# A change to a kernel

A Trainium2 kernel in Tile for eight cores. Each change is traced through the code before it is run; then its result is given, and at the end why.

## The reference

~~~python
import numpy as np
import jax
import jax.numpy as jnp
def _softmax(x, axis=-1):
    return jax.nn.softmax(x, axis=axis)
def _gelu(x):
    return jax.nn.gelu(x, approximate=True)
def _silu(x):
    return jax.nn.silu(x)
def _sigmoid(x):
    return jax.nn.sigmoid(x)
def _layernorm(x, axis=-1, eps=1e-05):
    m = jnp.mean(x, axis=axis, keepdims=True)
    v = jnp.var(x, axis=axis, keepdims=True)
    return (x - m) / jnp.sqrt(v + eps)
def _scatter_add(tgt, idx, src, axis=0):
    return tgt.at[idx].add(src)
def _segment_sum(src, seg, n):
    return jax.ops.segment_sum(src, seg, n)
kernel_name = 'mk_adj_resnorm_d1_adj_r2_bd391c'
def setup_float32(seed: int=0):
    np.random.seed(seed)
    _w = jnp.asarray
    def _rec_inputs():
        import jax
        import jax.numpy as jnp
        _gk = jax.random.key(0)
        x = -0.0004039 + 1 * jax.random.normal(jax.random.fold_in(_gk, 1), (64, 128, 384), jnp.float32)
        _w = (1.0 + jnp.arange(128, dtype=jnp.float32)) ** (-0.5)
        _w = _w / _w.mean()
        _pij = jnp.clip(0.125 * _w[:, None] * _w[None, :], 0.0, 1.0)
        _a = jax.random.uniform(jax.random.fold_in(_gk, 2), (64, 128, 128)) < _pij
        _af = _a.astype(jnp.float32)
        adj = _af
        return (x, adj)
    x, adj = _rec_inputs()
    def _L0_gnn_setup():
        import jax, jax.numpy as jnp
        import numpy as np
        B, S, H, L = (32, 256, 384, 2)
        def _layer_norm(z, a, b, eps=0.001):
            mu = jnp.mean(z, axis=-1, keepdims=True)
            sigma = jnp.std(z, axis=-1, keepdims=True, ddof=1)
            return (z - mu) / (sigma + eps) * a + b
        key = jax.random.key(0)
        ks = jax.random.split(key, 6)
        hidden_state = jax.random.normal(ks[0], (B, S, H), dtype=jnp.float32)
        adjacency_matrix = (jax.random.uniform(ks[1], (B, S, S)) < 0.2).astype(jnp.float32)
        W_left = 0.05 * jax.random.normal(ks[2], (L, H, H), dtype=jnp.float32)
        W_right = 0.05 * jax.random.normal(ks[3], (L, H, H), dtype=jnp.float32)
        W_lin = 0.05 * jax.random.normal(ks[4], (L, H, H), dtype=jnp.float32)
        b_lin = jnp.zeros((L, H), dtype=jnp.float32)
        ln_a = jnp.ones((L, H), dtype=jnp.float32)
        ln_b = jnp.zeros((L, H), dtype=jnp.float32)
        return {'hidden_state': hidden_state, 'adjacency_matrix': adjacency_matrix, 'W_left': W_left, 'W_right': W_right, 'W_lin': W_lin, 'b_lin': b_lin, 'ln_a': ln_a, 'ln_b': ln_b}
    _L0_gnn_all = _L0_gnn_setup()
    _L0_gnn_in = {k: v for k, v in _L0_gnn_all.items() if k in ('W_left', 'W_right', 'W_lin', 'b_lin', 'ln_a', 'ln_b')}
    del _L0_gnn_all
    return {'x': x, 'adj': adj, 'L0_gnn_W_left': _L0_gnn_in['W_left'], 'L0_gnn_W_right': _L0_gnn_in['W_right'], 'L0_gnn_W_lin': _L0_gnn_in['W_lin'], 'L0_gnn_b_lin': _L0_gnn_in['b_lin'], 'L0_gnn_ln_a': _L0_gnn_in['ln_a'], 'L0_gnn_ln_b': _L0_gnn_in['ln_b']}
def reference_float32(x, adj, L0_gnn_W_left, L0_gnn_W_right, L0_gnn_W_lin, L0_gnn_b_lin, L0_gnn_ln_a, L0_gnn_ln_b):
    import jax
    import jax.numpy as jnp
    def _L0_gnn_ref(hidden_state, adjacency_matrix, W_left, W_right, W_lin, b_lin, ln_a, ln_b):
        import jax, jax.numpy as jnp
        import numpy as np
        B, S, H, L = (32, 256, 384, 2)
        def _layer_norm(z, a, b, eps=0.001):
            mu = jnp.mean(z, axis=-1, keepdims=True)
            sigma = jnp.std(z, axis=-1, keepdims=True, ddof=1)
            return (z - mu) / (sigma + eps) * a + b
        temper = float(np.sqrt(H))
        adj = adjacency_matrix
        adj_tri = jnp.triu(adj, k=1)
        diag_mask = jnp.triu(adj, k=0) - adj_tri
        h = hidden_state
        for l in range(L):
            m_left = jnp.einsum('bsh,oh->bso', h, W_left[l])
            m_right = jnp.einsum('bsh,oh->bso', h, W_right[l])
            u_left = jnp.einsum('bih,bjh->bij', h, m_left) / temper
            u_right = jnp.einsum('bih,bjh->bij', h, m_right) / temper
            u = u_left * adj_tri + u_left * diag_mask + u_right * jnp.swapaxes(adj_tri, 1, 2)
            delta_exp_u = jnp.exp(u) * adj
            attention = delta_exp_u / (jnp.sum(delta_exp_u, axis=2, keepdims=True) + 1e-10)
            h_lin = jnp.einsum('bsh,oh->bso', h, W_lin[l]) + b_lin[l]
            ctx = jnp.matmul(attention, h_lin)
            h = jax.nn.relu(_layer_norm(ctx, ln_a[l], ln_b[l]))
        return h
    x = _layernorm(x + _L0_gnn_ref(x, adj, L0_gnn_W_left, L0_gnn_W_right, L0_gnn_W_lin, L0_gnn_b_lin, L0_gnn_ln_a, L0_gnn_ln_b), axis=-1)
    return x
_drawn_inputs = setup_float32
def setup_float32(seed=0):
    import zlib
    import numpy as np
    out = dict(_drawn_inputs(seed))
    spreads = {'L0_gnn_b_lin': (0.0, 0.1), 'L0_gnn_ln_a': (1.0, 0.2), 'L0_gnn_ln_b': (0.0, 0.1)}
    factors = {}
    for name, (base, spread) in spreads.items():
        noise = np.random.default_rng([zlib.crc32(name.encode()), seed]).standard_normal(out[name].shape)
        drawn = base * np.exp(spread * noise) if base else spread * noise
        out[name] = jnp.asarray(drawn.astype(out[name].dtype))
    for name, factor in factors.items():
        out[name] = (out[name] * factor).astype(out[name].dtype)
    return out
def setup_inputs():
    return {k: jnp.asarray(v).astype(jnp.bfloat16) for k, v in setup_float32(0).items()}
def reference(**inputs):
    out = reference_float32(**{k: v.astype(jnp.float32) for k, v in inputs.items()})
    return jax.tree.map(lambda v: v.astype(jnp.bfloat16), out)
~~~

## The kernel

This version passes the check below. Lines that stand in the diff are not repeated here, as marked.

~~~python
from concourse import bass, mybir
from concourse.libnrt import (
    PhysicalAddress,
    get_dma_mask_from_physical,
    logical_to_physical_core_id,
)
# ... lines 7 to 12 stand in the diff
S = 128
# ... lines 14 to 52 stand in the diff
        adjin = ins["adj"][:, :, :].rearrange("b s h -> s b h")
        nc.vector.memset(zeros[:], 0.0)
        nc.sync.dma_start(out=xt[0][:], in_=xin[:, 0:2, :])
        nc.scalar.dma_start(out=wl[0][:], in_=wview("L0_gnn_W_left", 0))
# ... lines 57 to 68 stand in the diff
        nc.sync.dma_start(out=wn[1][:], in_=wview("L0_gnn_W_lin", 1))
        nc.gpsimd.dma_start(out=blin[1][:], in_=ins["L0_gnn_b_lin"][1, :].partition_broadcast(S))
        nc.gpsimd.dma_start(out=ab1[:, 0, :], in_=ins["L0_gnn_ln_a"][1, :].partition_broadcast(S))
# ... lines 72 to 263 stand in the diff
                    if rank == 0:
                        inc = 0
                        for r in range(1, 8):
                            src = logical_to_physical_core_id(first + r, 0)
# ... lines 268 to 274 stand in the diff
                            )
# ... lines 276 to 296 stand in the diff
~~~

## The check

Each version is built for the chip and then run in the instruction-level simulator with its race detector on. The run must end, and the outputs must be finite and agree with the reference within bounds. A version can fail by a data race, a semaphore race, a deadlock, NaN or inf, wrong values, a read of memory that it has not written, or a refusal by the build. The simulator fills memory that was never written with NaN and refuses most reads of bytes that still belong to an earlier tile. Tile gives a tile its slot at its first write; tiles of one tag take their slots in the order in which the code first writes them, while other ready work may be reordered; a deadlock over slots is found when the kernel is built. The race detector takes semaphore waits and drains, with what follows from them, as order. Queue order serves between TensorE's matmuls and transposes, except in the row-tile case below; on another engine it does not order a compute instruction's write after an earlier compute instruction's read, whatever the distance. It also counts as data races, when nothing orders them, two engines on one PSUM bank and 32-partition quadrant, reads included; two matmuls from different row tiles of one tiling mode into one bank and quadrant; and two Pool instructions in which different Q7 cores both read or both write the same 16 partitions, the cores being counted from each operand's start partition. A wait on an engine's compute instruction covers its earlier compute instructions. Most reads of SBUF or PSUM bytes last written under another tensor's name are refused, padding included.

## Change 1, to the kernel above

~~~diff
--- before.py
+++ after.py
@@ -7,6 +7,7 @@
 from concourse.masks import make_identity
 AF = mybir.ActivationFunctionType
 OP = mybir.AluOpType
+ET = mybir.EngineType
 F32 = mybir.dt.float32
 BF = mybir.dt.bfloat16
 H = 384
@@ -14,39 +15,103 @@
 B = 8
 KC = 3
 NP = B // 2
+JOBS = ((0, 0), (0, 1), (0, 2), (1, 0), (0, 3), (1, 1), (1, 2), (1, 3))
+HOP = 0.2
 def input_shard_spec():
     cores = ("core_a", "core_b", "hbm")
     return {"x": (cores, None, None), "adj": (cores, None, None)}
+class Bank:
+    def __init__(self):
+        self.left = 0
+        self.slot = None
+        self.end = 0.0
+class Step:
+    def __init__(self, eng, cost, fn, deps, banks, prio, at):
+        self.eng, self.cost, self.fn = eng, cost, fn
+        self.deps, self.banks, self.prio, self.at = deps, banks, prio, at
+        self.end = None
+class Plan:
+    def __init__(self, banks):
+        self.steps = []
+        self.prio = 0
+        self.nbanks = banks
+    def add(self, eng, cost, fn, deps=(), banks=(), at=0.0):
+        s = Step(eng, cost, fn, [d for d in deps if d is not None], list(banks), (self.prio, len(self.steps)), at)
+        for b in s.banks:
+            b.left += 1
+        self.steps.append(s)
+        return s
+    def order(self):
+        free = {}
+        slots = [0.0] * self.nbanks
+        todo = list(self.steps)
+        done = []
+        while todo:
+            cand = {}
+            open_slots = [(t, i) for i, t in enumerate(slots) if t is not None]
+            for s in todo:
+                if any(d.end is None for d in s.deps):
+                    continue
+                est = max(free.get(s.eng, 0.0), s.at)
+                for d in s.deps:
+                    est = max(est, d.end + (0.05 if d.eng == s.eng else HOP))
+                need = [b for b in s.banks if b.slot is None]
+                if need:
+                    if not open_slots:
+                        continue
+                    est = max(est, min(open_slots)[0] + HOP)
+                cand.setdefault(s.eng, []).append((est, s))
+            best = None
+            for eng, lst in cand.items():
+                t0 = min(e for e, _ in lst)
+                e, s = min(((e, s) for e, s in lst if e <= t0 + 0.1), key=lambda v: v[1].prio)
+                if best is None or e < best[0]:
+                    best = (e, s)
+            e, s = best
+            for b in s.banks:
+                if b.slot is None:
+                    t, i = min((t, i) for i, t in enumerate(slots) if t is not None)
+                    b.slot = i
+                    slots[i] = None
+            s.end = e + s.cost
+            free[s.eng] = s.end
+            for b in s.banks:
+                b.left -= 1
+                b.end = max(b.end, s.end)
+                if b.left == 0:
+                    slots[b.slot] = b.end
+            todo.remove(s)
+            done.append(s)
+        return done
 def kernel(tc, ins, outs):
     nc = tc.nc
     out = outs[0]
     temper = float(H) ** 0.5
+    PE, ACT, DVE, POOL, SEND = "pe", "act", "dve", "pool", "send"
     with (
         tc.tile_pool(name="const", bufs=1) as const,
-        tc.tile_pool(name="work", bufs=2) as work,
-        tc.tile_pool(name="small", bufs=4) as small,
         tc.tile_pool(name="ps", bufs=1, space=bass.MemoryType.PSUM) as ps,
     ):
-        nc.scalar.preload_act_table_set("natural_log_exp_and_others")
-        recv = const.tile([S, 8, B, H], BF, name="recv")
-        xt = [const.tile([S, 2, H], BF, name=f"xt{g}") for g in range(NP)]
-        adj = const.tile([S, B, S], BF, name="adj")
-        adjT = [const.tile([S, 2, S], BF, name=f"adjT{g}") for g in range(NP)]
-        mlr = [const.tile([S, 2, 2, S], BF, name=f"mlr{g}") for g in range(NP)]
-        wl = [const.tile([S, KC, H], BF, name=f"wl{l}") for l in range(2)]
-        wr = [const.tile([S, KC, H], BF, name=f"wr{l}") for l in range(2)]
-        wn = [const.tile([S, KC, H], BF, name=f"wn{l}") for l in range(2)]
-        wT = [const.tile([S, KC, H], BF, name=f"wT{l}") for l in range(2)]
-        blin = [const.tile([S, H], BF, name=f"blin{l}") for l in range(2)]
-        ab1 = const.tile([S, 2, H], BF, name="ab1")
-        ab0 = const.tile([6, S], BF, name="ab0")
-        ab0T = const.tile([S, 6], F32, name="ab0T")
-        ident = const.tile([S, S], BF, name="ident")
-        zeros = const.tile([S, 4 * S], BF, name="zeros")
-        tiny = const.tile([S, 1], F32, name="tiny")
-        eps5 = const.tile([S, 1], F32, name="eps5")
-        def pst(shape, dt, tag, bufs):
-            return ps.tile(shape, dt, name=tag, tag=tag, bufs=bufs)
+        def sb(shape, dt, name):
+            return const.tile(shape, dt, name=name)
+        recv = sb([S, 8, B, H], BF, "recv")
+        xt = [sb([S, 2, H], BF, f"xt{g}") for g in range(NP)]
+        adj = [sb([S, 4, S], BF, f"adj{g}") for g in range(2)]
+        adjT = [sb([S, 2, S], BF, f"adjT{g}") for g in range(NP)]
+        mlr = [sb([S, 2, 2, S], BF, f"mlr{g}") for g in range(NP)]
+        wl = [sb([S, KC, H], BF, f"wl{l}") for l in range(2)]
+        wr = [sb([S, KC, H], BF, f"wr{l}") for l in range(2)]
+        wn = [sb([S, KC, H], BF, f"wn{l}") for l in range(2)]
+        wT = [sb([S, KC, H], BF, f"wT{l}") for l in range(2)]
+        blin = [sb([S, H], BF, f"blin{l}") for l in range(2)]
+        ab1 = sb([S, 2, H], BF, "ab1")
+        ab0 = sb([6, S], BF, "ab0")
+        ab0T = sb([S, 6], F32, "ab0T")
+        ident = sb([S, S], BF, "ident")
+        zeros = sb([S, 4 * S], BF, "zeros")
+        tiny = sb([S, 1], F32, "tiny")
+        eps5 = sb([S, 1], F32, "eps5")
+        bank = [ps.tile([S, 4 * S], F32, name=f"bank{i}", tag=f"bank{i}") for i in range(8)]
         def wview(name, l):
             return ins[name][l, :, :].rearrange("(k p) h -> p k h", p=S)
         xin = ins["x"][:, :, :].rearrange("b s h -> s b h")
@@ -57,12 +122,14 @@
         nc.sync.dma_start(out=wr[0][:], in_=wview("L0_gnn_W_right", 0))
         make_identity(nc, ident[:])
         nc.scalar.dma_start(out=wn[0][:], in_=wview("L0_gnn_W_lin", 0))
-        nc.sync.dma_start(out=adj[:], in_=adjin)
+        nc.sync.dma_start(out=xt[1][:], in_=xin[:, 2:4, :])
+        nc.sync.dma_start(out=adj[0][:], in_=adjin[:, 0:4, :])
         nc.gpsimd.dma_start(out=blin[0][:], in_=ins["L0_gnn_b_lin"][0, :].partition_broadcast(S))
-        nc.sync.dma_start(out=xt[1][:], in_=xin[:, 2:4, :])
+        nc.scalar.preload_act_table_set("natural_log_exp_and_others")
         nc.gpsimd.dma_start(out=ab0[0:3, :], in_=ins["L0_gnn_ln_a"][0, :].rearrange("(k p) -> k p", p=S))
         nc.gpsimd.dma_start(out=ab0[3:6, :], in_=ins["L0_gnn_ln_b"][0, :].rearrange("(k p) -> k p", p=S))
         nc.sync.dma_start(out=xt[2][:], in_=xin[:, 4:6, :])
+        nc.sync.dma_start(out=adj[1][:], in_=adjin[:, 4:8, :])
         nc.sync.dma_start(out=xt[3][:], in_=xin[:, 6:8, :])
         nc.sync.dma_start(out=wl[1][:], in_=wview("L0_gnn_W_left", 1))
         nc.sync.dma_start(out=wr[1][:], in_=wview("L0_gnn_W_right", 1))
@@ -72,192 +139,397 @@
         nc.gpsimd.dma_start(out=ab1[:, 1, :], in_=ins["L0_gnn_ln_b"][1, :].partition_broadcast(S))
         nc.gpsimd.memset(tiny[:], 1e-36)
         nc.gpsimd.memset(eps5[:], 1e-5)
-        warm = pst([S, 4 * S], F32, "q", 2)
-        for _ in range(8):
-            nc.tensor.matmul(out=warm[:], lhsT=zeros[:, 0:S], rhs=zeros[:], start=True, stop=True)
-        def small_t(w):
-            return small.tile([S, w], F32, name=f"s{w}", tag=f"s{w}", bufs=16)
-        def evac(eng, dst, src):
-            if eng is nc.scalar:
-                nc.scalar.copy(dst, src)
+        plan = Plan(8)
+        add = plan.add
+        def f32v(b, w):
+            return bank[b.slot][:, 0:w]
+        def bfv(b, w):
+            return bank[b.slot][:].bitcast(BF)[:, 0:w]
+        def load(at):
+            return add("dma", 0.0, lambda: None, at=at)
+        d_x = [load(t) for t in (3.2, 6.6, 8.6, 10.0)]
+        d_wl0, d_wr0, d_wn0 = load(4.1), load(5.0), load(6.0)
+        d_adj = [load(7.6), load(9.4)]
+        d_blin0, d_ab0 = load(7.8), load(8.2)
+        d_wl1, d_wr1, d_wn1 = load(11.0), load(12.0), load(13.0)
+        d_blin1, d_ab1 = load(12.0), load(12.5)
+        def warm():
+            b = Bank()
+            for _ in range(8):
+                add(
+                    PE,
+                    0.427,
+                    lambda: nc.tensor.matmul(
+                        out=f32v(b, 512), lhsT=zeros[:, 0:S], rhs=zeros[:], start=True, stop=True
+                    ),
+                    banks=[b],
+                )
+        def transpose_all(pairs):
+            for o, i in pairs:
+                nc.tensor.transpose(out=o, in_=i, identity=ident[:])
+        def copy(eng, o, i):
+            if eng == ACT:
+                nc.scalar.copy(o, i)
             else:
-                eng.tensor_copy(dst, src)
-        def prep_w(l):
+                nc.vector.tensor_copy(o, i)
+        s_wT = {}
+        def prep_w(l, dma, engs):
+            deps = []
             for c in range(KC):
-                pt = pst([S, H], BF, "tp", 1)
+                b = Bank()
+                p = add(
+                    PE,
+                    0.2,
+                    lambda b=b, c=c: transpose_all(
+                        [
+                            (bfv(b, H)[:, k * S : (k + 1) * S], wn[l][:, k, c * S : (c + 1) * S])
+                            for k in range(KC)
+                        ]
+                    ),
+                    deps=[dma],
+                    banks=[b],
+                )
+                deps.append(
+                    add(
+                        engs[c],
+                        0.27 if engs[c] == DVE else 0.4,
+                        lambda b=b, c=c: copy(engs[c], wT[l][:, c, :], bfv(b, H)),
+                        deps=[p],
+                        banks=[b],
+                    )
+                )
+            s_wT[l] = deps
+        s_ab0 = [None]
+        def prep_ab0():
+            b = Bank()
+            def tr():
+                nc.tensor.transpose(out=bfv(b, 6), in_=ab0[:], identity=ident[0:6, 0:6])
+            p = add(PE, 0.05, tr, deps=[d_ab0], banks=[b])
+            s_ab0[0] = add(DVE, 0.07, lambda: nc.vector.tensor_copy(ab0T[:], bfv(b, 6)), deps=[p], banks=[b])
+        s_adjT, s_mlr = {}, {}
+        def prep_adj(g):
+            b = Bank()
+            src = adj[g // 2]
+            o = 2 * (g % 2)
+            p = add(
+                PE,
+                0.14,
+                lambda: transpose_all([(bfv(b, 256)[:, i * S : (i + 1) * S], src[:, o + i, :]) for i in range(2)]),
+                deps=[d_adj[g // 2]],
+                banks=[b],
+            )
+            c = add(
+                DVE,
+                0.2,
+                lambda: nc.vector.tensor_copy(adjT[g][:], bfv(b, 256).rearrange("p (n s) -> p n s", s=S)),
+                deps=[p],
+                banks=[b],
+            )
+            def sel(dst, src_, cmp, fj, cm):
+                nc.gpsimd.affine_select(
+                    out=dst, in_=src_, pattern=[[0, 2], [fj, S]], compare_op=cmp, fill=0.0, base=0, channel_multiplier=cm
+                )
+            m1 = add(
+                POOL,
+                0.36,
+                lambda: sel(mlr[g][:, :, 1, :], src[:, o : o + 2, :], OP.is_gt, 1, -1),
+                deps=[d_adj[g // 2]],
+            )
+            m0 = add(POOL, 0.36, lambda: sel(mlr[g][:, :, 0, :], adjT[g][:], OP.is_ge, -1, 1), deps=[c])
+            s_adjT[g] = c
+            s_mlr[g] = [m0, m1]
+        def attention(l, g, hT, hdeps, wdeps):
+            tag = f"{l}{g}"
+            q = sb([S, KC, 2, 2, S], BF, "q" + tag)
+            hl = sb([S, 2, H + 1], BF, "hl" + tag)
+            t = sb([S, 2, 2, S], F32, "t" + tag)
+            u = sb([S, 2, S], F32, "u" + tag)
+            e = sb([S, 2, S], BF, "e" + tag)
+            em = sb([S, 2, S], BF, "em" + tag)
+            add(POOL, 0.05, lambda: nc.gpsimd.memset(hl[:, :, H : H + 1], 1.0))
+            def qmm(b, c, side):
+                w = (wl, wr)[side][l]
                 for k in range(KC):
-                    nc.tensor.transpose(
-                        out=pt[:, k * S : (k + 1) * S],
-                        in_=wn[l][:, k, c * S : (c + 1) * S],
-                        identity=ident[:],
-                    )
-                evac(nc.vector, wT[l][:, c, :], pt[:])
-        def prep_ab0():
-            pt = pst([S, 6], BF, "tp", 1)
-            nc.tensor.transpose(out=pt[:], in_=ab0[:], identity=ident[0:6, 0:6])
-            nc.vector.tensor_copy(ab0T[:], pt[:])
-        def prep_adj(g):
-            pt = pst([S, 2, S], BF, "tp", 1)
+                    nc.tensor.matmul(
+                        out=f32v(b, 512)[:, side * 256 : side * 256 + 256],
+                        lhsT=w[:, k, c * S : (c + 1) * S],
+                        rhs=hT[:, k, :, :],
+                        start=k == 0,
+                        stop=k == KC - 1,
+                    )
+            qs = []
+            for c in range(KC):
+                b = Bank()
+                p0 = add(PE, 0.394, lambda b=b, c=c: qmm(b, c, 0), deps=hdeps + [wdeps[0]], banks=[b])
+                p1 = add(PE, 0.394, lambda b=b, c=c: qmm(b, c, 1), deps=[p0, wdeps[1]], banks=[b])
+                qs.append(
+                    add(
+                        ACT,
+                        0.478,
+                        lambda b=b, c=c: nc.scalar.copy(q[:, c, :, :, :].rearrange("p a n s -> p (a n s)"), f32v(b, 512)),
+                        deps=[p1],
+                        banks=[b],
+                    )
+                )
+            def lin(b, i):
+                for k in range(KC):
+                    nc.tensor.matmul(
+                        out=f32v(b, H), lhsT=hT[:, k, i, :], rhs=wT[l][:, k, :], start=k == 0, stop=k == KC - 1
+                    )
+            hls = []
             for i in range(2):
-                nc.tensor.transpose(out=pt[:, i, :], in_=adj[:, 2 * g + i, :], identity=ident[:])
-            nc.vector.tensor_copy(adjT[g][:], pt[:])
-            nc.gpsimd.affine_select(
-                out=mlr[g][:, :, 0, :],
-                in_=adjT[g][:],
-                pattern=[[0, 2], [-1, S]],
-                compare_op=OP.is_ge,
-                fill=0.0,
-                base=0,
-                channel_multiplier=1,
-            )
-            nc.gpsimd.affine_select(
-                out=mlr[g][:, :, 1, :],
-                in_=adj[:, 2 * g : 2 * g + 2, :],
-                pattern=[[0, 2], [1, S]],
-                compare_op=OP.is_gt,
-                fill=0.0,
-                base=0,
-                channel_multiplier=-1,
-            )
-        def load_h(g):
-            hT = work.tile([S, KC, 2, S], BF, name="hT0", tag="hT0", bufs=2)
-            pt = pst([S, KC, 2, S], BF, "tp", 1)
-            for i in range(2):
-                for c in range(KC):
-                    nc.tensor.transpose(
-                        out=pt[:, c, i, :], in_=xt[g][:, i, c * S : (c + 1) * S], identity=ident[:]
-                    )
-            nc.scalar.copy(hT[:], pt[:])
-            return hT
-        def attention(l, hT, g):
-            q = work.tile([S, KC, 2, 2, S], BF, name="qsb", tag="qsb", bufs=2)
-            for c in range(KC):
-                pq = pst([S, 2, 2, S], F32, "q", 2)
-                for side, w in ((0, wl[l]), (1, wr[l])):
+                b = Bank()
+                p = add(PE, 0.59, lambda b=b, i=i: lin(b, i), deps=hdeps + s_wT[l], banks=[b])
+                hls.append(
+                    add(
+                        DVE,
+                        0.469,
+                        lambda b=b, i=i: nc.vector.tensor_tensor(
+                            out=hl[:, i, 0:H], in0=f32v(b, H), in1=blin[l][:], op=OP.add
+                        ),
+                        deps=[p, (d_blin0, d_blin1)[l]],
+                        banks=[b],
+                    )
+                )
+            bs = Bank()
+            def score():
+                for i in range(2):
                     for k in range(KC):
                         nc.tensor.matmul(
-                            out=pq[:, side, :, :],
-                            lhsT=w[:, k, c * S : (c + 1) * S],
-                            rhs=hT[:, k, :, :],
+                            out=f32v(bs, 512)[:, i * 256 : i * 256 + 256].rearrange("p (a s) -> p a s", s=S),
+                            lhsT=hT[:, k, i, :],
+                            rhs=q[:, k, :, i, :],
                             start=k == 0,
                             stop=k == KC - 1,
                         )
-                nc.scalar.copy(q[:, c, :, :, :], pq[:])
-            hls = []
+            p = add(PE, 0.79, score, deps=qs, banks=[bs])
+            m = add(
+                DVE,
+                0.602,
+                lambda: nc.vector.tensor_tensor(
+                    out=t[:], in0=f32v(bs, 512).rearrange("p (n a s) -> p n a s", a=2, s=S), in1=mlr[g][:], op=OP.mult
+                ),
+                deps=[p] + s_mlr[g],
+                banks=[bs],
+            )
+            a = add(
+                POOL,
+                0.7,
+                lambda: nc.gpsimd.tensor_tensor(out=u[:], in0=t[:, :, 0, :], in1=t[:, :, 1, :], op=OP.add),
+                deps=[m],
+            )
+            x = add(
+                ACT,
+                0.307,
+                lambda: nc.scalar.activation(out=e[:], in_=u[:], func=AF.Exp, scale=1.0 / temper),
+                deps=[a],
+            )
+            y = add(
+                POOL,
+                0.625,
+                lambda: nc.gpsimd.tensor_tensor(out=em[:], in0=e[:], in1=adjT[g][:], op=OP.mult),
+                deps=[x, s_adjT[g]],
+            )
+            stat = sb([S, 2, 2], F32, "stat" + tag)
+            es = sb([S, 2], F32, "es" + tag)
+            sg = sb([S, 2, 2], F32, "sg" + tag)
+            r = sb([S, 2], F32, "r" + tag)
+            nb = sb([S, 2], F32, "nb" + tag)
+            pcs, agg = [], []
             for i in range(2):
-                pl = pst([S, H], F32, "lin", 1)
-                for k in range(KC):
-                    nc.tensor.matmul(
-                        out=pl[:], lhsT=hT[:, k, i, :], rhs=wT[l][:, k, :], start=k == 0, stop=k == KC - 1
-                    )
-                hl = work.tile([S, H + 1], BF, name="hl", tag="hl", bufs=6)
-                nc.gpsimd.memset(hl[:, H : H + 1], 1.0)
-                nc.vector.tensor_tensor(out=hl[:, 0:H], in0=pl[:], in1=blin[l][:], op=OP.add)
-                hls.append(hl)
-            sc = pst([S, 2, 2, S], F32, "sc", 1)
+                b = Bank()
+                st = sb([S, 6], F32, f"st{tag}{i}")
+                p = add(
+                    PE,
+                    0.2,
+                    lambda b=b, i=i: nc.tensor.matmul(
+                        out=f32v(b, H + 1), lhsT=em[:, i, :], rhs=hl[:, i, :], start=True, stop=True
+                    ),
+                    deps=[y, hls[i]],
+                    banks=[b],
+                )
+                def stats(b=b, i=i, st=st):
+                    nc.vector.bn_stats(st[:], f32v(b, H))
+                    nc.vector.bn_aggr(stat[:, i, :], st[:])
+                    nc.vector.tensor_scalar(
+                        es[:, i : i + 1], f32v(b, H + 1)[:, H : H + 1], 1e-3, 1e-13, op0=OP.mult, op1=OP.add
+                    )
+                agg.append(add(DVE, 0.61, stats, deps=[p], banks=[b]))
+                pcs.append(b)
+            def lnexp():
+                nc.scalar.activation(
+                    out=sg[:, :, 0], in_=stat[:, :, 1], func=AF.Ln, scale=H / (H - 1.0), bias=tiny[:]
+                )
+                nc.scalar.activation(out=sg[:, :, 1], in_=sg[:, :, 0], func=AF.Exp, scale=0.5)
+            le = add(ACT, 0.4, lnexp, deps=agg)
+            def recip():
+                nc.vector.tensor_tensor(out=r[:], in0=sg[:, :, 1], in1=es[:], op=OP.add)
+                nc.vector.reciprocal(r[:], r[:])
+                nc.vector.scalar_tensor_tensor(
+                    out=nb[:], in0=stat[:, :, 0], scalar=-1.0, in1=r[:], op0=OP.mult, op1=OP.mult
+                )
+            rc = add(DVE, 0.25, recip, deps=[le])
+            return pcs, stat, r, nb, rc
+        def layer0(g):
+            hT = sb([S, KC, 2, S], BF, f"hTa{g}")
+            b = Bank()
+            p = add(
+                PE,
+                0.42,
+                lambda: transpose_all(
+                    [
+                        (bfv(b, 768)[:, (2 * c + i) * S : (2 * c + i + 1) * S], xt[g][:, i, c * S : (c + 1) * S])
+                        for i in range(2)
+                        for c in range(KC)
+                    ]
+                ),
+                deps=[d_x[g]],
+                banks=[b],
+            )
+            h = add(
+                DVE,
+                0.46,
+                lambda: nc.vector.tensor_copy(hT[:].rearrange("p k n s -> p (k n s)"), bfv(b, 768)),
+                deps=[p],
+                banks=[b],
+            )
+            pcs, stat, r, nb, rc = attention(0, g, hT, [h], [d_wl0, d_wr0])
+            t1 = sb([S, 2, H], BF, f"t1{g}")
+            ts = []
             for i in range(2):
-                for k in range(KC):
-                    nc.tensor.matmul(
-                        out=sc[:, i, :, :],
-                        lhsT=hT[:, k, i, :],
-                        rhs=q[:, k, :, i, :],
-                        start=k == 0,
-                        stop=k == KC - 1,
-                    )
-            t = work.tile([S, 2, 2, S], F32, name="t", tag="t", bufs=2)
-            nc.vector.tensor_tensor(out=t[:], in0=sc[:], in1=mlr[g][:], op=OP.mult)
-            u = work.tile([S, 2, S], F32, name="u", tag="u", bufs=2)
-            nc.vector.tensor_tensor(out=u[:], in0=t[:, :, 0, :], in1=t[:, :, 1, :], op=OP.add)
-            e = work.tile([S, 2, S], BF, name="e", tag="e", bufs=2)
-            nc.scalar.activation(out=e[:], in_=u[:], func=AF.Exp, scale=1.0 / temper)
-            em = work.tile([S, 2, S], BF, name="em", tag="em", bufs=3)
-            nc.gpsimd.tensor_tensor(out=em[:], in0=e[:], in1=adjT[g][:], op=OP.mult)
-            return em, hls
-        def context(em, hls):
-            stat = small.tile([S, 2, 2], F32, name="stat", tag="stat", bufs=6)
-            es = small_t(2)
-            pcs = []
+                ts.append(
+                    add(
+                        DVE,
+                        0.53,
+                        lambda i=i: nc.vector.tensor_scalar(
+                            t1[:, i, :],
+                            f32v(pcs[i], H),
+                            stat[:, i, 0:1],
+                            r[:, i : i + 1],
+                            op0=OP.subtract,
+                            op1=OP.mult,
+                        ),
+                        deps=[rc],
+                        banks=[pcs[i]],
+                    )
+                )
+            hT1 = sb([S, KC, 2, S], BF, f"hTb{g}")
+            b1 = Bank()
+            p = add(
+                PE,
+                0.42,
+                lambda: transpose_all(
+                    [
+                        (bfv(b1, 768)[:, (2 * c + i) * S : (2 * c + i + 1) * S], t1[:, i, c * S : (c + 1) * S])
+                        for i in range(2)
+                        for c in range(KC)
+                    ]
+                ),
+                deps=ts,
+                banks=[b1],
+            )
+            hs = []
+            for c in range(KC):
+                hs.append(
+                    add(
+                        ACT,
+                        0.451,
+                        lambda c=c: nc.scalar.activation(
+                            out=hT1[:, c, :, :].rearrange("p n s -> p (n s)"),
+                            in_=bfv(b1, 768)[:, c * 256 : c * 256 + 256],
+                            func=AF.Relu,
+                            scale=ab0T[:, c : c + 1],
+                            bias=ab0T[:, 3 + c : 4 + c],
+                        ),
+                        deps=[p, s_ab0[0]],
+                        banks=[b1],
+                    )
+                )
+            return hT1, hs
+        def layer1(g, hT, hdeps, send, tail):
+            pcs, stat, r, nb, rc = attention(1, g, hT, hdeps, [d_wl1, d_wr1])
+            ta = sb([S, 2, H], BF, f"ta{g}")
+            tb = sb([S, 2, H], BF, f"tb{g}")
+            tcc = sb([S, 2, H], BF, f"tc{g}")
+            y = sb([S, 2, H], F32, f"y{g}")
+            o = sb([S, 2, H], BF, f"o{g}")
+            fs = sb([S, 2, 2], F32, f"fs{g}")
+            fl = sb([S, 2, 2], F32, f"fl{g}")
+            fb = sb([S, 2], F32, f"fb{g}")
+            def bcast(k):
+                return ab1[:, k : k + 1, :].to_broadcast([S, 2, H])
+            norm = [
+                add(
+                    ACT,
+                    0.56,
+                    lambda i=i: nc.scalar.activation(
+                        out=ta[:, i, :], in_=f32v(pcs[i], H), func=AF.Identity, scale=r[:, i : i + 1], bias=nb[:, i : i + 1]
+                    ),
+                    deps=[rc],
+                    banks=[pcs[i]],
+                )
+                for i in range(2)
+            ]
+            aggs = []
             for i in range(2):
-                pc = pst([S, H + 1], F32, "ctx", 3)
-                nc.tensor.matmul(out=pc[:], lhsT=em[:, i, :], rhs=hls[i][:], start=True, stop=True)
-                st = small.tile([S, 6], F32, name="st6", tag="st6", bufs=8)
-                nc.vector.bn_stats(st[:], pc[:, 0:H])
-                nc.vector.bn_aggr(stat[:, i, :], st[:])
-                nc.vector.tensor_scalar(es[:, i : i + 1], pc[:, H : H + 1], 1e-3, 1e-13, op0=OP.mult, op1=OP.add)
-                pcs.append(pc)
-            a = small_t(2)
-            nc.scalar.activation(out=a[:], in_=stat[:, :, 1], func=AF.Ln, scale=H / (H - 1.0), bias=tiny[:])
-            s = small_t(2)
-            nc.scalar.activation(out=s[:], in_=a[:], func=AF.Exp, scale=0.5)
-            d = small_t(2)
-            nc.vector.tensor_tensor(out=d[:], in0=s[:], in1=es[:], op=OP.add)
-            r = small_t(2)
-            nc.vector.reciprocal(r[:], d[:])
-            return pcs, stat, r
-        def affine(eng, dst, src, mu, r):
-            if eng is nc.scalar:
-                nb = small_t(1)
-                nc.vector.scalar_tensor_tensor(out=nb[:], in0=mu, scalar=-1.0, in1=r, op0=OP.mult, op1=OP.mult)
-                nc.scalar.activation(out=dst, in_=src, func=AF.Identity, scale=r, bias=nb[:])
+                m = add(
+                    DVE,
+                    0.27,
+                    lambda i=i: nc.vector.tensor_tensor(out=tb[:, i, :], in0=ta[:, i, :], in1=ab1[:, 0, :], op=OP.mult),
+                    deps=[norm[i], d_ab1],
+                )
+                eng, obj, cost = (DVE, nc.vector, 0.27) if tail else (POOL, nc.gpsimd, 0.9)
+                a = add(
+                    eng,
+                    cost,
+                    lambda i=i, obj=obj: obj.tensor_tensor(out=tcc[:, i, :], in0=tb[:, i, :], in1=ab1[:, 1, :], op=OP.add),
+                    deps=[m],
+                )
+                def resid(i=i):
+                    nc.vector.scalar_tensor_tensor(
+                        out=y[:, i, :], in0=tcc[:, i, :], scalar=0.0, in1=xt[g][:, i, :], op0=OP.max, op1=OP.add
+                    )
+                    st = sb([S, 6], F32, f"fst{g}{i}")
+                    nc.vector.bn_stats(st[:], y[:, i, :])
+                    nc.vector.bn_aggr(fs[:, i, :], st[:])
+                aggs.append(add(DVE, 1.02, resid, deps=[a]))
+            def rstd(i, n):
+                nc.scalar.activation(out=fl[:, i : i + n, 0], in_=fs[:, i : i + n, 1], func=AF.Ln, bias=eps5[:])
+                nc.scalar.activation(out=fl[:, i : i + n, 1], in_=fl[:, i : i + n, 0], func=AF.Exp, scale=-0.5)
+            def nbias(i, n):
+                nc.vector.scalar_tensor_tensor(
+                    out=fb[:, i : i + n],
+                    in0=fs[:, i : i + n, 0],
+                    scalar=-1.0,
+                    in1=fl[:, i : i + n, 1],
+                    op0=OP.mult,
+                    op1=OP.mult,
+                )
+            def final_act(i):
+                nc.scalar.activation(
+                    out=o[:, i, :], in_=y[:, i, :], func=AF.Identity, scale=fl[:, i, 1:2], bias=fb[:, i : i + 1]
+                )
+            def final_dve(i):
+                nc.vector.tensor_scalar(
+                    o[:, i, :], y[:, i, :], fs[:, i, 0:1], fl[:, i, 1:2], op0=OP.subtract, op1=OP.mult
+                )
+            if tail:
+                for i in range(2):
+                    le = add(ACT, 0.4, lambda i=i: rstd(i, 1), deps=[aggs[i]])
+                    f = add(DVE, 0.39, lambda i=i: final_dve(i), deps=[le])
+                    add(SEND, 0.5, lambda i=i: send(2 * g + i, 1, o[:, i : i + 1, :]), deps=[f])
             else:
-                eng.tensor_scalar(dst, src, mu, r, op0=OP.subtract, op1=OP.mult)
-        def layer0(g):
-            hT = load_h(g)
-            em, hls = attention(0, hT, g)
-            pcs, stat, r = context(em, hls)
-            t1 = work.tile([S, 2, H], BF, name="t1", tag="t1", bufs=2)
-            for i in range(2):
-                affine((nc.vector, nc.scalar)[i], t1[:, i, :], pcs[i][:, 0:H], stat[:, i, 0:1], r[:, i : i + 1])
-            hT1 = work.tile([S, KC, 2, S], BF, name="hT1", tag="hT1", bufs=4)
-            pt = pst([S, KC, 2, S], BF, "tp", 1)
-            for c in range(KC):
-                for i in range(2):
-                    nc.tensor.transpose(
-                        out=pt[:, c, i, :], in_=t1[:, i, c * S : (c + 1) * S], identity=ident[:]
-                    )
-                nc.scalar.activation(
-                    out=hT1[:, c, :, :],
-                    in_=pt[:, c, :, :],
-                    func=AF.Relu,
-                    scale=ab0T[:, c : c + 1],
-                    bias=ab0T[:, 3 + c : 4 + c],
-                )
-            return hT1
-        def layer1(g, hT, send, tail):
-            em, hls = attention(1, hT, g)
-            pcs, stat, r = context(em, hls)
-            fst = small.tile([S, 2, 2], F32, name="stat", tag="stat", bufs=6)
-            o = work.tile([S, 2, H], BF, name="o", tag="o", bufs=4)
-            ys = []
-            for i in range(2):
-                t1 = work.tile([S, H], BF, name="t1b", tag="t1b", bufs=3)
-                nc.vector.scalar_tensor_tensor(
-                    out=t1[:], in0=pcs[i][:, 0:H], scalar=stat[:, i, 0:1], in1=ab1[:, 0, :], op0=OP.subtract, op1=OP.mult
-                )
-                t2 = work.tile([S, H], BF, name="t2", tag="t2", bufs=3)
-                nc.vector.scalar_tensor_tensor(
-                    out=t2[:], in0=t1[:], scalar=r[:, i : i + 1], in1=ab1[:, 1, :], op0=OP.mult, op1=OP.add
-                )
-                y = work.tile([S, H], F32, name="y", tag="y", bufs=4)
-                nc.vector.scalar_tensor_tensor(
-                    out=y[:], in0=t2[:], scalar=0.0, in1=xt[g][:, i, :], op0=OP.max, op1=OP.add
-                )
-                st = small.tile([S, 6], F32, name="st6", tag="st6", bufs=8)
-                nc.vector.bn_stats(st[:], y[:])
-                nc.vector.bn_aggr(fst[:, i, :], st[:])
-                ys.append(y)
-            a = small_t(2)
-            nc.scalar.activation(out=a[:], in_=fst[:, :, 1], func=AF.Ln, bias=eps5[:])
-            rstd = small_t(2)
-            nc.scalar.activation(out=rstd[:], in_=a[:], func=AF.Exp, scale=-0.5)
-            for i in range(2):
-                affine((nc.vector, nc.scalar)[i], o[:, i, :], ys[i][:], fst[:, i, 0:1], rstd[:, i : i + 1])
-            send(2 * g, 2, o)
+                le = add(ACT, 0.4, lambda: rstd(0, 2), deps=aggs)
+                f = add(DVE, 0.07, lambda: nbias(0, 2), deps=[le])
+                fin = [add(ACT, 0.6, lambda i=i: final_act(i), deps=[f]) for i in range(2)]
+                add(SEND, 0.5, lambda: send(2 * g, 2, o[:]), deps=fin)
         outv = out[:, :, :].rearrange("(r b) s h -> s r b h", b=B)
-        with tc.collective(replica_groups=[list(range(8))], shared_outs=[recv[:]], sems=NP) as cc:
+        nsem = NP + 1
+        with tc.collective(replica_groups=[list(range(8))], shared_outs=[recv[:]], sems=nsem) as cc:
+            sems = list(cc.sems)
             def send(b0, n, o):
-                sem = cc.sems[b0 // 2]
-                for arm in tc.SwitchCoreId([mybir.EngineType.Pool, mybir.EngineType.SP], n=128):
+                sem = sems.pop(0)
+                for arm in tc.SwitchCoreId([ET.Pool, ET.SP], n=128):
                     rank = arm.logical % 8
                     first = arm.logical - rank
                     root = PhysicalAddress.from_phys(logical_to_physical_core_id(first, 0), node_id=arm.pa.node_id)
@@ -268,7 +540,7 @@
                             inc += bin(get_dma_mask_from_physical(src, arm.pa.phys)).count("1")
                         cc.wait_entry_barrier(synchronizes=[recv[:]])
                         cc.wait_inc(sem, inc, acquire=[recv[:, :, b0 : b0 + n, :]])
-                        nc.sync.dma_start(out=outv[:, 0, b0 : b0 + n, :], in_=o[:])
+                        nc.sync.dma_start(out=outv[:, 0, b0 : b0 + n, :], in_=o)
                         for j in range(n):
                             nc.sync.dma_start(
                                 out=outv[:, 1:8, b0 + j, :], in_=recv[:, 1:8, b0 + j, :]
@@ -276,21 +548,28 @@
                     else:
                         cc.remote_dma(
                             recv[:, rank, b0 : b0 + n, :],
-                            o[:],
+                            o,
                             remote_sem=sem,
                             pid=root.pnc,
                             routing_id=root.rid,
                             dma_engine_mask=get_dma_mask_from_physical(arm.pa.phys, root.phys),
                         )
+            warm()
             h1 = {}
-            for l, g in ((0, 0), (0, 1), (1, 0), (0, 2), (0, 3), (1, 1), (1, 2), (1, 3)):
+            for n, (l, g) in enumerate(JOBS):
+                plan.prio = n
                 if l == 0:
+                    if g == 0:
+                        prep_w(0, d_wn0, [DVE] * 3)
+                        prep_ab0()
                     prep_adj(g)
-                    if g == 0:
-                        prep_w(0)
-                        prep_ab0()
                     h1[g] = layer0(g)
                 else:
                     if g == 0:
-                        prep_w(1)
-                    layer1(g, h1[g], send, g == NP - 1)
+                        prep_w(1, d_wn1, [DVE] * 3)
+                    layer1(g, *h1[g], send, n == len(JOBS) - 1)
+            steps = plan.order()
+            print({e: (round(max(s.end for s in steps if s.eng==e),1), round(sum(s.cost for s in steps if s.eng==e),1)) for e in ("pe","act","dve","pool","send")})
+            with tc.manual_schedule(engines={ET.PE, ET.Activation, ET.DVE, ET.Pool}):
+                for s in steps:
+                    s.fn()
~~~

### Trace

1. Hunks, in order.
- Imports: adds `ET`.
- Planner: adds `JOBS`, `Bank`, `Step` and `Plan`, in plain Python.
- Pools: `work` and `small` go. Every SBUF tile comes from `const` through `sb(shape, dt, name)`. Eight PSUM tiles `bank0..7` replace the tagged PSUM tiles. `adj` becomes two tiles.
- Loads: reordered, with the table preload moved later.
- Compute: rewritten as steps whose closures run later, on views `f32v`/`bfv`.
- Collective: `sems=NP` becomes `NP + 1`. `send` takes an AP and pops a semaphore. The last group sends in halves.
- Driver: `plan.order()`, then the closures run inside `tc.manual_schedule` for PE, ACT, DVE and Pool.

2. Does SBUF still fit with one slot per name? Bytes per partition, small tiles padded to 32.
- Base: recv 49152, xt 6144, adj 2048, adjT 2048, mlr 4096, weights 18432, blin 1536, ab1 1536, ab0 256, ab0T 32, ident 256, zeros 1024, tiny and eps5 64. Sum 86624.
- Per attention: q 3072, hl 1568, t 2048, u 1024, e 512, em 512, seven statistics tiles 224. That is 8960, times 8 = 71680.
- Layer 0: 3 × 1536 × 4 = 18432.
- Layer 1: 4608 + 3072 + 1536 + 160 = 9376, times 4 = 37504.
- The sum is 214240, against 224 − 16 = 208 KiB = 212992 by the Trainium skill's SBUF page. If every name were distinct, that would be over.

3. Are all names distinct? Attention names its tile `"t" + tag` with `tag = f"{l}{g}"`, so layer 1 makes `t10..t13`. Layer 0 writes `t1 = sb([S, 2, H], BF, f"t1{g}")`, which is also `t10..t13`. The earlier list `xt{g}` in this one-buffer pool needs the name to act as the tag, so each pair shares one slot of max(1536, 2048) = 2048. That removes 4 × 1536 = 6144, correcting step 2 to 208096, which is about 4,700 below the usable space of about 212,800. No other pair coincides: `st000` differs from `stat00`, and `ta0`, `tb0`, `tc0`, `fst00` and `es00` are single.

4. Does the shared slot break anything? For g = 0, `t1` is first written by the DVE normalisation and last read by the transposes into `b1`. The `hs` activations depend on those, and layer 1's q matmuls on `hs`. Layer 1's `t` is first written by `m`, after scores, after q. So the old tile's accessors all precede the new first write in emission order. The tile() calls run layer 0 before layer 1 too. `m` writes all of `t` before Pool reads it. Neither a slot cycle nor a stale read follows.

5. PSUM space: eight tiles of 512 × 4 = 2048 bytes are exactly eight banks, with no other PSUM tile.

6. Can the planner put two occupants in one bank? A slot becomes `None` when taken, and returns to a time only when `b.left == 0`, after every step naming that Bank has been emitted. Closures read `b.slot` after `order()`. The next occupant's write is therefore traced after the last reader of the same tile, and Tile orders them.

7. Accumulation flags. A q bank runs side 0 with k = 0, 1, 2, then side 1 with start at k = 0. By the PSUM page that start clears the whole bank's bits, but side 0 has already finished and its data stays. Scores do the same for i = 0 then 1. lin and context have one group per bank. Transposes do not accumulate.

8. Do late-bound closures take wrong variables? Loop lambdas carry `b=b, c=c, i=i`. `stats` and `resid` bind through defaults. `warm`, `prep_adj`, `prep_ab0` and the score each have one Bank per call. In `layer0`, `b` and `b1` are separate and never reassigned. `p`, `a`, `m` and `f` are reassigned but used only in dependency lists. The tiles `e`, `u`, `t` and `r` are not rebound.

9. Is any read emitted before its writer? The context matmul reads `hl[:, i, :]` with 385 columns; column 384 comes from a Pool memset that no step lists as a dependency. The eight memsets have est 0 and cost 0.05, so Pool takes them from 0 to 0.35 in plan time. The first load is at 3.2, so all precede any context step. `tiny`, `eps5`, `zeros` and `ident` are written before the plan. `es` comes from `agg`, `sg` from `le`, and `ab0T` is listed in `deps=[p, s_ab0[0]]`. The mask halves are both in `s_mlr[g]`. `fb3` is neither written nor read.

10. Can the planner run out of slots with `best` None? q and lin banks drain to ACT or DVE without another bank. A score bank waits for masks, which need one adjacency bank, at lower plan time. Context holds two until `t1` or `norm`, neither needing a third. Eight simultaneous half-held contexts would be needed to jam it; the staggered loads do not suggest that, though the full schedule is not run here by hand.

11. Layouts. The transpose column (2c+i)·128 matches `p (k n s)`. q column side·256 + n·128 + s matches `p (a n s)`. Score column i·256 + a·128 + s matches `p (n a s)` and mlr `[S, n, a, S]`. Relu reads c·256. All agree. The qmm output is flat 256 columns and its rhs is `[S, 2, S]`, also 256 elements; whether the builder compares ranks is not printed.

12. Operands. Pool's `tensor_tensor` calls read t, e, adjT, tb and ab1, all SBUF from partition 0, so each core keeps its own partitions. PSUM matmul writes are fp32, and the transposes are bf16 in and out through bitcast. A VectorE op takes at most one tensor input from PSUM, pointer scalars not counted. ACT and DVE both read context banks in layer 1: stats on DVE, then `norm` after `rc`, an ordered chain.

13. Numbers. Layer 1 computes pc·r − mean·r, then times a, plus b, with bf16 at three stages. This is the same affine with one more rounding before a residual and normalisation, small beside a bf16 output.

14. Semaphores. Groups 0, 1 and 2 pop one each; the tail pops two: 3 + 2 = 5 = `nsem`. Every arm in one send uses the same `sem`. The tail has b0 = 6, n = 1, then b0 = 7; recv slices 6:7 and 7:8 are disjoint, and `o[:, i : i + 1, :]` has shape `[S, 1, H]`, as has `outv[:, 0, b0 : b0 + n, :]`. `inc` still counts seven senders for each semaphore.

15. Could the fixed order deadlock? Each engine follows one linear order that respects the data dependencies. Sends follow their final step; the root waits on senders that do not wait for the root's data. The core switch inside the manual region rests on the builder, whose lines are left out.

16. Weighing. The tightest point was SBUF, closed at 208096 bytes by the shared `t1{g}` name. The riskiest new access is that slot's reuse, closed by the dependency `hs` → q → `m`. What remains is builder acceptance of the flat matmul output and of the switch in the manual region. The forecast is a pass.

Verdict before the run: it passes the check (chance of passing: 70 in 100).

### Result

The version passed the check.

## Why change 1 passed

A near version gave wrong values:

~~~text
AssertionError: relative error 4.414847e-01 > 2e-2
assert 0.44148467233242916 < 0.02
~~~

From that version to this one:

~~~diff
--- before.py
+++ after.py
@@ -292,10 +292,10 @@
                     )
                 )
-            b = Bank()
+            bs = Bank()
             def score():
                 for i in range(2):
                     for k in range(KC):
                         nc.tensor.matmul(
-                            out=f32v(b, 512)[:, i * 256 : i * 256 + 256].rearrange("p (a s) -> p a s", s=S),
+                            out=f32v(bs, 512)[:, i * 256 : i * 256 + 256].rearrange("p (a s) -> p a s", s=S),
                             lhsT=hT[:, k, i, :],
                             rhs=q[:, k, :, i, :],
@@ -303,18 +303,18 @@
                             stop=k == KC - 1,
                         )
-            p = add(PE, 0.79, score, deps=qs, banks=[b])
+            p = add(PE, 0.79, score, deps=qs, banks=[bs])
             m = add(
                 DVE,
                 0.602,
                 lambda: nc.vector.tensor_tensor(
-                    out=t[:], in0=f32v(b, 512).rearrange("p (n a s) -> p n a s", a=2, s=S), in1=mlr[g][:], op=OP.mult
+                    out=t[:], in0=f32v(bs, 512).rearrange("p (n a s) -> p n a s", a=2, s=S), in1=mlr[g][:], op=OP.mult
                 ),
                 deps=[p] + s_mlr[g],
-                banks=[b],
+                banks=[bs],
             )
             a = add(
-                DVE,
+                POOL,
                 0.7,
-                lambda: nc.vector.tensor_tensor(out=u[:], in0=t[:, :, 0, :], in1=t[:, :, 1, :], op=OP.add),
+                lambda: nc.gpsimd.tensor_tensor(out=u[:], in0=t[:, :, 0, :], in1=t[:, :, 1, :], op=OP.add),
                 deps=[m],
             )
~~~

The easiest place to break is the delayed closures. Python resolves a free variable when the closure runs, and every `s.fn()` runs after `plan.order()`, long after `attention` has returned. In that function the q, lin and context loops each execute `b = Bank()`. Loop lambdas survive because they carry `b=b`. `score` and the lambda of `m` carry no default, so they need a name that no loop rebinds: `bs = Bank()`, used in both closures and in `banks=[bs]`.

The near version used plain `b` there. Its `banks=[b]` reserved the score's Bank at planning time, but the closures later read the Bank of the last context loop pass (i = 1). Scores were therefore written to, and read from, that Bank's slot, which the plan at that moment may hold free or give to another live occupant. The writer and the reader agreed with each other, so corruption needs an occupant whose live data is overwritten, or one that overwrites the scores before `m`. All of it goes through the same `bank{i}` tiles, whose accesses Tile orders. That fits finite wrong numbers, relative error 0.441 against 2e-2, with no race. Which occupant was hit is not printed.

The move of `a` from `nc.vector` to `nc.gpsimd` keeps the same sum of the same fp32 tiles; it changes the engine, and with it the planner's order, but not the `Bank` that a closure names.

On a chip. No chip run of this version is shown, and a pass in the simulator leaves that open.

The trace in hindsight. Step 8 decided it: it asked about late-bound closures and found that the score has "one Bank per call", which is true, and is enough only because no loop rebinds `bs`. It did not say that the context loop rebinds `b`, and step 16 ranked the shared SBUF slot as the greater risk. The byte sums recount to 214240 and 208096, leaving about 4,700.

The pass settles, for the build and simulator, the space, the flat matmul output of step 11 and the core switch of step 15. Step 3 took the name as the tag by inference. Step 10 closed slot exhaustion on a guess about staggered loads; the pass shows only that this plan completed.

To carry over. When kernel instructions are moved into closures that run after planning, check every free variable against later rebinding in the same function, above all the one that selects a PSUM bank, because the plan may reserve one bank while the closure uses another.
